# Routed expert layer, causal multi-head attention, then a second routed expert layer

A Trainium2 kernel in raw Bass, and a series of changes to it. Each change is traced through the code, then its result is given.

The kernel runs one routed expert layer, causal attention over eight head pairs, and a second routed expert layer, for 2048 tokens of width 128. TensorE fills the eight PSUM banks of `ps`; ScalarE and VectorE copy, activate and add from them, while DMA queues stage weights and head pairs through ring buffers. In `experts`, eight chunks of four experts are gathered, passed through both projections, and accumulated in banks 4 to 7; `close` ends the sums and `turn_sums` transposes them into banks 0 and 1. Weights of the first expert layer are transposed chunk by chunk by `turn_weights` into banks 4 to 6 and taken out by `copy_weights`. All order between engines comes from counted semaphores, several of which carry a head start so that the first users of a buffer pass.

## The inputs

The reference program's inputs, by name, type and shape:

~~~text
L0_attn_x: float32 [2, 1024, 128]
L0_attn_W_kv_down: float32 [128, 128]
L0_attn_W_k_up: float32 [128, 128]
L0_attn_W_v_up: float32 [128, 128]
L0_attn_W_q: float32 [128, 128]
L0_attn_W_q_rope: float32 [128, 32]
L0_attn_W_k_rope: float32 [128, 32]
L0_attn_W_o: float32 [128, 128]
L0_ffn_gate_weight: float32 [32, 128]
L0_ffn_gate_up_proj: float32 [32, 192, 128]
L0_ffn_down_proj: float32 [32, 128, 96]
~~~

## The kernel

This version passes the check below. Parts that the changes do not touch are left out, as marked.

~~~python
from contextlib import ExitStack
import numpy as np
import concourse.bass as bass
from concourse import mybir
F32 = mybir.dt.float32
F32R = mybir.dt.float32r
BF16 = mybir.dt.bfloat16
ALU = mybir.AluOpType
ACT = mybir.ActivationFunctionType
AX = mybir.AxisListType
P = 128
B, T, D = 2, 1024, 128
N = B * T
NT = N // P
TB = T // P
NH, HD, DR = 16, 8, 32
E, F, TOPK, CAP = 32, 96, 8, 128
CE = 4
NCH = E // CE
BANK = 512
NPAIR = NH // 2
ROPE3 = 3 * DR
NOPE3 = 3 * HD
ROWS = ROPE3 + NOPE3
VW = 32
SCALE = 1.0 / float(np.sqrt(HD + DR))
EPS = 1e-5
UNROUTED = 4096.0
MASKED = -1e30
LOWEST = -3e38
TAKEN = -1e38
NG = 4
TG = NT // NG
LEAST = CAP * E // TOPK // P + 1
NEAR = (LEAST + 1) * P
RING = 2
WRING = 4
STILL = LEAST - 2
HALFQ = T // BANK
STEPS = [(0, 0), (0, 1), (0, 2), (0, 3), (1, 0), (1, 1), (1, 2), (1, 3), (1, 7), (1, 6), (1, 5), (1, 4)]
EARLY = max(n for n, (j, i) in enumerate(STEPS) if j == 0 or i < BANK // P)
OPENS = [min(n for n, (jj, _) in enumerate(STEPS) if jj == j) for j in range(T // BANK)]
CLOSES = [max(n for n, (jj, _) in enumerate(STEPS) if jj == j) for j in range(T // BANK)]
NS = len(STEPS)
DIAG = [n for n, (j, i) in enumerate(STEPS) if i * P >= j * BANK]
UNITS = []
# ... lines 47 to 51 left out
EARLYU = sum(1 for u in UNITS if u[0] < BANK // P)
NU = len(UNITS)
def column(b, t):
    return (t // BANK * B + b) * BANK + t % BANK
def turn_bank(n, i):
    return WBANK[i] if n == 2 and i < RING else i % RING
def piece(c):
    return slice(column(c // HALFQ, c % HALFQ * BANK), column(c // HALFQ, c % HALFQ * BANK) + BANK)
SHARE = [4, 3, 2, 2, 4, 4, 4, 4, 2, 2, 3, 4]
LATE = OPENS[1]
TH = BANK // P
BEFORE = [sum(SHARE[:n]) for n in range(NS + 1)]
LATETURN, OLDOUT, EARLYTURN, NEWOUT = 0, 1, 4, CLOSES[0] + 2
MBANKS = 3
def quarter(n, k):
    return BEFORE[n] + SHARE[n] * k // 4
TURNPLACES = [quarter(n, 2) for n in (LATETURN, OLDOUT, EARLYTURN, NEWOUT)]
ROUND = NU + len(TURNPLACES)
def unit_place(m):
    return m + sum(1 for v in TURNPLACES if v <= m)
def turn_place(i):
    return TURNPLACES[i] + i
def ring_bank(place):
    return 7 - place % MBANKS
def out_bank(pair, j):
    return ring_bank(turn_place((3, 1)[j])) if pair + 1 + j < NPAIR else 5
NC = N // BANK
YORDER = (2, 3, 1, 0)
HORDER = (0, 2, 1, 3)
ORDER = ((0, 1, 2, 3), YORDER, HORDER)
TORDER = ((0, 1, 2, 3), YORDER, HORDER, HORDER)
WBANK = (6, 7, 2, 3)
LBANK = ((2, 7), (6, 7))
PBANK = ((2, 3), (6, 5))
VALUES = [4 * NC + 2 + 4 * g for g in range(NG)]
NOPES = [(0, 0), (1, 0), (0, 2), (1, 2), (0, 1), (1, 1), (0, 3), (1, 3)]
ASM = [(side, c, h) for side in range(2) for h in range(2) for c in range(N // BANK)]
ASMBANK = ((2, 3, 4, 5), (0, 6, 7, 2), (3, 4, 5, 1), (0, 6, 7, 2))
NB = 6
BYDVE = [3] + [k for k in range(N // BANK, len(ASM)) if k % 4 >= 2]
def asm_outs(k):
    return k + 1 - sum(1 for v in BYDVE if v <= k), sum(1 for v in BYDVE if v <= k)
def build(nc, x_in, w_kv_down, w_k_up, w_v_up, w_q, w_q_rope, w_k_rope, w_o,
          gate_weight, gate_up_proj, down_proj, squares, cos3, sin3, iota, tokinfo, out):
    ctx = ExitStack()
    def sb(name, shape, dt=F32, stack=None):
        return (stack or ctx).enter_context(nc.sbuf_tensor(name, shape, dt))
    def sem(name):
        return ctx.enter_context(nc.semaphore(name))
    def flat(a):
        return a.rearrange("p a b -> p (a b)")
# ... lines 103 to 106 left out
    with ctx:
        guT_d = nc.dram_tensor("guT_d", [NCH, P, CE * 2 * F], F32).ap()
        dnT_d = nc.dram_tensor("dnT_d", [NCH, F, CE * D], F32).ap()
        kn_d = nc.dram_tensor("kn_d", [2, NH * HD, N], F32).ap()
        qn_d = nc.dram_tensor("qn_d", [2, NH * HD, N], F32).ap()
# ... lines 112 to 183 left out
        V = sb("V", [P, NT, NH, HD], F32, att)
# ... lines 185 to 209 left out
        ps = ctx.enter_context(nc.psum_tensor("ps", [P, 8, BANK], F32))
# ... lines 211 to 267 left out
        def _(e):
# ... lines 269 to 312 left out
            def pair_step(pair, p, half):
                stage_shift(pair + 1, 1 - p, 0)
                e.wait_ge(scores_done, pair * 2 * NS + 2 * EARLY + 2)
                stage_pair(pair + RING, p, 0)
                e.wait_ge(scores_done, (pair + 1) * 2 * NS)
                stage_pair(pair + RING, p, 1)
                stage_shift(pair + 1, 1 - p, 1)
# ... lines 320 to 341 left out
        def _(e):
# ... lines 343 to 396 left out
            def stage_values(pair, p):
                e.wait_ge(pv_done, NS * (pair + 1))
                e.tensor_copy(Vst[p][:, :, :, 0:HD], V[:, :, bass.ds(pair * 2, 2), :]).then_inc(vst_ready, 1)
            def causal(pair, p):
                for n in DIAG:
                    j, kt = STEPS[n]
                    lo = kt * P - j * BANK
                    for b in range(B):
                        e.wait_ge(probs_ready, pair * 2 * NS + 2 * n + b + 1 + RING)
                        block = probs[n % RING][:, 2 * b:2 * b + 2, lo:lo + P]
                        e.affine_select(block, block, [[0, 2], [1, P]], ALU.is_ge, zero, base=0, channel_multiplier=-1).then_inc(masked, 1)
# ... lines 408 to 429 left out
            for pair in range(NPAIR):
                causal(pair, pair % RING)
            e.wait_ge(vst_ready, NPAIR)
            e.wait_ge(wo_done, 1)
            split(1)
        @blk.scalar
        def _(e):
# ... lines 437 to 441 left out
            e.wait_ge(unit_set, 1)
            def table_for(f):
                e.activation(spare[:, :], unit[:, :], f)
            table_for(ACT.Sqrt)
            def root(m, i):
                g = ORDER[m][i]
                t = slice(g * TG, (g + 1) * TG)
                e.wait_ge(var_ready, m * NG + i + 1)
                e.activation(sd[:, t], var[:, t], ACT.Sqrt).then_inc(sd_ready, 1)
            def turned_out(n, i):
                g = TORDER[n][i]
                e.wait_ge(turned, n * NG + i + 1)
                e.activation(xnT[:, g * BANK:(g + 1) * BANK], ps[:, turn_bank(n, i), :], ACT.Copy).then_inc(xnT_ready, 1)
            def first_part(k, i):
                g = ORDER[2 * k][i]
                t = slice(g * TG, (g + 1) * TG)
                e.wait_ge(xn_ready, 2 * k * NT + (i + 1) * TG)
                e.activation(xp[:, t, 0, :], xn[:, t, :], ACT.Copy).then_inc(part0, 1)
            def copy_logits(k, i):
                g = ORDER[2 * k][i]
                e.wait_ge(logits_done, k * NG + i + 1)
                e.activation(flat(lg[:, g * TG:(g + 1) * TG, :]), ps[:, LBANK[k][i % RING], g * TG * E:(g + 1) * TG * E], ACT.Copy).then_inc(lg_copied, 1)
            def second_part(k, i):
                g = ORDER[2 * k][i]
                t = slice(g * TG, (g + 1) * TG)
                e.wait_ge(rem1, k * NG + i + 1)
                e.activation(xp[:, t, 1, :], rem[i][:, :, :], ACT.Copy).then_inc(part1, 1)
            def exps(k):
                e.wait_ge(soft, 2 * (k + 1))
                e.activation(ze[:, :, :], ze[:, :, :], ACT.Exp).then_inc(exp_done, 1)
            def info_high(k):
                e.wait_ge(pr_ready, k + 1)
                e.activation(info[:, 2, :, :], pr[:, :, :], ACT.Copy).then_inc(info_step, 1)
            def info_mid(k):
                e.wait_ge(info_step, 3 * k + 2)
                e.activation(info[:, 3, :, :], wr[:, :, :], ACT.Copy).then_inc(info_step, 1)
            def experts(k):
                def gather_out(c, p):
                    e.wait_ge(gathered, k * NCH + c + 1)
                    e.wait_ge(gu_done, k * NCH + c + 1)
                    e.activation(flat(bufT[p][:, :, :]), ps[:, 0, :], ACT.Copy).then_inc(bufT_ready, 1)
                def step(c, p, h=0, first=False, last=False):
                    e.wait_ge(gu_done, k * NCH + c + 1 + RING)
                    e.wait_ge(silu_step, 2 * (k * NCH + c) + 1)
                    e.activation(flat(th[:, :, :]), ps[0:F, 1, :], ACT.Tanh, scale=0.5).then_inc(th_ready, 1)
                    if first and k == 0:
                        copy_weights(6)
                    if not last and not first:
                        gather_out(c + 1, 1 - p)
                    e.wait_ge(eo_done, k * NCH + c + 1 + RING)
                    e.wait_ge(slots_ready, k * NCH + c + 1)
                    e.wait_ge(combined, CE * (k * NCH + c + 1))
                    for q in range(CE):
                        ins = e.activation(eoh[p][:, q, :], ps[:, 1 + q // 2, q * D:(q + 1) * D], ACT.Copy, scale=wslot[p][:, q:q + 1])
                        if q % 2:
                            ins.then_inc(eoh_ready, 1)
                    if first:
                        gather_out(c + 1, 1 - p)
                        if k == 0:
                            copy_weights(7)
                info_high(k)
                gather_out(0, 0)
                info_mid(k)
                if k == 0:
                    copy_weights(5)
                step(0, 0, first=True)
                ring_loop(e, step, 1, NCH - 2)
                step(NCH - 1, 1, last=True)
                for i, j in enumerate(YORDER):
                    if j >= 1:
                        e.wait_ge(y_closed, k * (NC - 1) + i + 1)
                    else:
                        e.wait_ge(combined, ((k + 1) * NCH + RING) * CE)
                    e.activation(yT[:, j * BANK:(j + 1) * BANK], ps[:, 4 + j, :], ACT.Copy).then_inc(yT_ready, 1)
                    if k == 0 and i == 1:
                        table_for(ACT.Sqrt)
            def copy_weights(c):
                e.wait_ge(gu_turned, c + 1)
                e.activation(gus[c][:, :, :, :].rearrange("p (g e) s f -> p g (e s f)", g=2), ps[:, 4:6, 0:CE * F], ACT.Copy).then_inc(w_copied, 1)
                e.wait_ge(w_turned, c + 1)
                e.activation(flat(dns[c][:, :, :]), ps[0:F, 6, :], ACT.Copy).then_inc(w_copied, 1)
            root(0, 0)
            e.wait_ge(gate_turned, 1)
            e.activation(gateT[:, :], ps[:, 2, 0:E], ACT.Copy).then_inc(gate_copied, 1)
            root(0, 1)
            turned_out(0, 0)
            root(0, 2)
            first_part(0, 0)
            turned_out(0, 1)
            root(0, 3)
            copy_logits(0, 0)
            first_part(0, 1)
            turned_out(0, 2)
            copy_logits(0, 1)
            second_part(0, 0)
            first_part(0, 2)
            turned_out(0, 3)
            copy_logits(0, 2)
            copy_weights(0)
            first_part(0, 3)
            second_part(0, 1)
            copy_logits(0, 3)
            copy_weights(1)
            second_part(0, 2)
            table_for(ACT.Exp)
            copy_weights(2)
            second_part(0, 3)
            copy_weights(3)
            exps(0)
            copy_weights(4)
            experts(0)
            e.wait_ge(consts_in, 32)
            for c in range(NC):
                rows = slice(c * DR, (c + 1) * DR)
# ... lines 556 to 559 left out
            def compressed(i):
                c = YORDER[i]
                e.wait_ge(ckv_done, i + 1)
                e.activation(ckvT[:, c * BANK:(c + 1) * BANK], ps[:, 2 + i % RING, :], ACT.Copy).then_inc(ckvT_ready, 1)
            turned_out(1, 0)
            root(1, 2)
# ... lines 566 to 605 left out
            def copy_values(pair, j):
                e.wait_ge(pv_done, (pair + 2) * NS + CLOSES[j] + 1)
                e.wait_ge(o_turned, pair * 2 + j + 1)
                e.activation(oS[j][:, :], ps[:, 4, :], ACT.Copy).then_inc(oS_ready, 1)
            def pair_step(pair, p, half, first=False):
                if first:
                    e.wait_ge(nl_ready, 2 * NC)
                for n, (j, kt) in enumerate(STEPS):
                    lo = max(0, kt * P - j * BANK)
                    for b in range(B):
                        e.wait_ge(scores_done, pair * 2 * NS + 2 * n + b + 1)
                        if b == 0:
                            e.wait_ge(pv_done, (pair + 2) * NS + n + 1 - RING)
                        e.activation(probs[n % RING][:, 2 * b:2 * b + 2, lo:BANK], ps[:, 2 * b:2 * b + 2, lo:BANK],
                                     ACT.Exp, scale=SCALE).then_inc(probs_ready, 1)
                    if n == 0 and not first:
                        copy_values(pair - 1, 1)
# ... lines 623 to 655 left out
        def _(e):
# ... lines 657 to 680 left out
            def variance(m, i):
                t = group(ORDER[m][i])
                e.wait_ge(moments, NT * m + TG * (i + 1))
                e.tensor_scalar(var[:, t], mv[:, t, 1], EPS, None, ALU.add).then_inc(var_ready, 1)
            def norm(m, i):
                g = ORDER[m][i]
# ... lines 687 to 823 left out
            def experts(k):
# ... lines 825 to 837 left out
                def place_far(c, p):
                    with e.If(n > NEAR // P):
                        for q in range(CE):
                            if c * CE + q >= 1:
                                e.wait_ge(far_used[k], c * CE + q)
                            e.tensor_scalar(far[:, :], iota_s[:, NEAR:N], tok[p][:, q:q + 1], None, ALU.is_equal).then_inc(placed_far[k], 1)
                def place_near(c, p):
                    u = k * NCH + c
                    for q in range(CE):
                        e.wait_ge(combined, (u + 1) * CE + q + 1)
                        e.tensor_scalar(place[q][:, :], iota_s[:, 0:NEAR], tok[p][:, q:q + 1], None, ALU.is_equal).then_inc(placed, 1)
                def step(c, p):
                    u = k * NCH + c
                    last = c == NCH - 1
                    if last:
                        place_far(c - 1, 1 - p)
                        place_near(c - 1, 1 - p)
                    e.wait_ge(th_ready, u + 1)
                    e.scalar_tensor_tensor(out=flat(ga[:, :, :]), in0=flat(th[:, :, :]), scalar=1.0, in1=ps[0:F, 1, :],
                                           op0=ALU.add, op1=ALU.mult).then_inc(silu_step, 1)
                    e.wait_ge(silu_step, 2 * u + 2)
                    e.tensor_tensor(flat(hT[:, :, :]), flat(ga[:, :, :]), ps[0:F, 2, :], ALU.mult).then_inc(silu_step, 1)
                    if last:
                        place_near(c, p)
                    elif c >= 1:
                        place_far(c - 1, 1 - p)
                        place_near(c - 1, 1 - p)
                    if not last and c >= 1:
                        slots(c + 1, 1 - p)
                    if c + 2 < NCH:
                        still_hots(c + 2, p, 0, STILL - 1)
                    for q in range(CE):
                        if q % 2 == 0:
                            e.wait_ge(eoh_ready, 2 * u + q // 2 + 1)
                        ins = e.scalar_tensor_tensor(out=eol[p][:, q, :], in0=ps[:, 1 + q // 2, q * D:(q + 1) * D], scalar=wslot[p][:, q:q + 1],
                                                     in1=eoh[p][:, q, :], op0=ALU.mult, op1=ALU.subtract)
                        if q % 2:
                            ins.then_inc(eol_ready, 1)
                    if c == 0:
                        slots(1, 1)
                    if c + 2 < NCH:
                        still_hots(c + 2, p, STILL - 1)
                        more_hots(c + 2, p, n)
# ... lines 881 to 948 left out
            for k in BYDVE:
                side, c, h = ASM[k]
                e.wait_ge(asm_done, k + 1)
                e.tensor_copy((Qst, Kst)[side][0][h][0:ROWS, piece(c)], ps[0:ROWS, ASMBANK[k // NC][c], :]).then_inc(asm_dve, 1)
            def maxima(pair, first, last):
                for m in range(first, last):
                    jt, o, w, q, nq = UNITS[m]
                    s = ps[:, ring_bank(unit_place(m)), 0:nq * w]
                    to = mxh[0 if jt < TH else 1 + o // BANK][:, q:q + nq, jt % TH]
                    e.wait_ge(mscores_done, pair * NU + m + 1)
                    if nq == 1 and o + w == (jt + 1) * P:
                        if pair * NU + m >= RING:
                            e.wait_ge(mx_ready, pair * NU + m + 1)
                        e.tensor_tensor_reduce(summed[m % RING][:, 0:w], s, maskf[:, BANK - w:BANK], 1.0, LOWEST,
                                               ALU.add, ALU.max, to).then_inc(mx_ready, 1)
                    else:
                        e.tensor_reduce(to, s.rearrange("p (q k) -> p q k", k=w), AX.X, ALU.max).then_inc(mx_ready, 1)
            def shift(pair, j):
                if pair >= 1:
                    e.wait_ge(shift_in[j][(pair - 1) % RING], 32 * ((pair - 1) // RING + 1))
                e.wait_ge(mx_turned, 2 * pair + j + 2)
                e.tensor_scalar(shf[j][:, :], ps[0:4 * TH, ring_bank(turn_place((2, 0)[j])), 0:P], -1.0, None, ALU.mult).then_inc(shf_ready, 1)
            def join(pair):
                e.wait_ge(mx_ready, (pair + 1) * NU + RING)
                e.tensor_tensor(mx[:, :, :], mxh[1][:, :, :], mxh[2][:, :, :], ALU.max).then_inc(mx_joined, 1)
            def normalise(pair, j):
                u = pair * 2 + j
# ... lines 976 to 984 left out
                ins.then_inc(attn_ready, 1)
            def attend(pair, first=False, last=False):
                late, old, early, new = TURNPLACES
                if last:
                    shift(pair, 1)
                    normalise(pair - 1, 1)
                    normalise(pair, 0)
                    half_early()
                    return
                maxima(pair + 1, 0, late)
                shift(pair, 1)
                maxima(pair + 1, late, old)
                if not first:
                    normalise(pair - 1, 1)
                maxima(pair + 1, old, early)
                shift(pair + 1, 0)
                maxima(pair + 1, early, new)
                normalise(pair, 0)
                maxima(pair + 1, new, NU)
                join(pair + 1)
            e.wait_ge(mask_const, 2)
            maxima(0, 0, TURNPLACES[2])
            shift(0, 0)
            maxima(0, TURNPLACES[2], NU)
            join(0)
            for pair in range(NPAIR):
                attend(pair, first=pair == 0, last=pair == NPAIR - 1)
            route(1)
            experts(1)
            for g in range(NG):
                add(2, g)
        @blk.tensor
        def _(e):
            e.sem_inc(gu_done, RING)
            e.sem_inc(eo_done, RING)
# ... lines 1020 to 1024 left out
            e.sem_inc(o_turned, 2)
            def idle_work(bank, times):
                for _ in range(times):
                    e.matmul(ps[:, bank, :], zerosb[:, 0:P], zerosb[:, :], start=True, stop=True, skip_group_check=True)
            def turn(n, i, src, idle=0):
                g = TORDER[n][i]
                e.wait_ge(xnT_ready, n * NG + i + 1)
                idle_work(turn_bank(n, i), idle)
                if n != 2:
                    e.wait_ge(xn_ready, (n - n // 3) * NT + (i + 1) * TG)
                for q in range(TG):
                    ins = e.transpose(ps[:, turn_bank(n, i), q * P:(q + 1) * P], src[:, g * TG + q, :], ident)
                ins.then_inc(turned, 1)
            def logits(k, i, idle=1):
                g = ORDER[2 * k][i]
                if i >= RING:
                    e.wait_ge(lg_copied, k * NG + i - RING + 1)
                idle_work(LBANK[k][i % RING], idle)
                e.wait_ge(xnT_ready, 3 * k * NG + i + 1 + RING)
                for t in range(g * TG, (g + 1) * TG):
                    ins = e.matmul(ps[:, LBANK[k][i % RING], t * E:(t + 1) * E], xnT[:, t * P:(t + 1) * P], gateT[:, :], start=True, stop=True)
                ins.then_inc(logits_done, 1)
            def turn_weights(c, idle=1):
                e.wait_ge(w_copied, 2 * c + 1)
                idle_work(4, idle)
                e.wait_ge(nat_in[c % WRING], 32 * (c // WRING + 1))
                for q in range(2 * CE):
                    ins = e.transpose(ps[:, 4 + q // CE, (q % CE) * F:(q % CE + 1) * F], wgn[c % WRING][:, q, :], ident[0:F, 0:F])
                ins.then_inc(gu_turned, 1)
                e.wait_ge(w_copied, 2 * c + 2)
                for q in range(CE):
                    ins = e.transpose(ps[0:F, 6, q * D:(q + 1) * D], wdn[c % WRING][:, q, :], ident)
                ins.then_inc(w_turned, 1)
            def positions(k, i):
                g = ORDER[2 * k][i]
                e.wait_ge(routed, k * NG + i + 1)
                own, rest = PBANK[k]
                if g == 0:
                    e.wait_ge(lg_copied, k * NG + 3)
                    e.matmul(ps[:, own, 0:TG * E], beforeb[:, :], flat(maskb[:, 0:TG, :]), start=True, stop=False, skip_group_check=True)
                    for t in range(TG - 1):
                        ins = e.matmul(ps[:, own, (t + 1) * E:TG * E].rearrange("p (t e) -> p t e", e=E), onesb[:, :],
                                       maskb[:, t:t + 1, :].broadcast_to([P, TG - 1 - t, E]), start=False, stop=t == TG - 2, skip_group_check=True)
                    ins.then_inc(pos_done, 1)
                    e.matmul(ps[:, rest, TG * E:], zerosb[:, 0:P], zerosb[:, TG * E:], start=True, stop=False, skip_group_check=True)
                else:
                    e.matmul(ps[:, rest, g * TG * E:(g + 1) * TG * E], beforeb[:, :], flat(maskb[:, g * TG:(g + 1) * TG, :]), start=False, stop=False, skip_group_check=True)
                for t in range(g * TG, (g + 1) * TG):
                    to = max(t + 1, TG)
                    if to < NT:
                        ins = e.matmul(ps[:, rest, to * E:].rearrange("p (t e) -> p t e", e=E), onesb[:, :],
                                       maskb[:, t:t + 1, :].broadcast_to([P, NT - to, E]), start=False, stop=t == NT - 2, skip_group_check=True)
                if g == NG - 1:
                    ins.then_inc(pos_done, 1)
            def experts(k):
# ... lines 1080 to 1082 left out
                def index(c, p, t, first=False, last=False):
                    for q in range(CE):
                        ins = e.matmul(ps[:, 3, q * 8:q * 8 + 5], onehot[p][:, bass.ds(t, 1), q, :].rearrange("p o c -> p (o c)"),
                                       info[:, :, bass.ds(t, 1), c * CE + q].rearrange("p w a -> p (w a)"),
                                       start=first and q == 0, stop=last, skip_group_check=True)
                    if last:
                        ins.then_inc(indexed, 1)
# ... lines 1090 to 1098 left out
                def gather_still(c, p, with_index=True):
                    u = k * NCH + c
                    e.wait_ge(bufT_ready, u + 1)
                    e.wait_ge(idx_ready, u + 1)
                    e.wait_ge(split_done, k * NG + 1)
                    for t in range(STILL):
                        e.wait_ge(still_ready, u * STILL + t + 1)
                        gather_tile(c, p, t, with_index, first=t == 0)
                def gather_more(c, p, with_index=True):
# ... lines 1108 to 1111 left out
                    gather_tile(c, p, n - 1, with_index, last=True)
                def find(c, p):
                    e.wait_ge(info_ready, k + 1)
                    e.wait_ge(idx_ready, k * NCH + c + 1)
                    for t in range(STILL):
                        index(c, p, t, first=t == 0)
                    with e.Fori(STILL, n - 1) as t:
                        index(c, p, t)
                    index(c, p, n - 1, last=True)
                def turn_sums(i):
                    e.wait_ge(yT_ready, k * NC + i + 1)
                    e.wait_ge(added, 2 * k * NG + i + 1)
                    for q in range(TG):
                        t = YORDER[i] * TG + q
                        ins = e.transpose(ps[:, i % RING, q * D:(q + 1) * D], yT[:, t * P:(t + 1) * P], ident)
                    ins.then_inc(y_turned, 1)
                def close(p):
                    for j in (2, 3):
                        e.matmul(ps[:, 4 + j, :], zerosb[:, 0:P], zerosb[:, :], start=False, stop=True, skip_group_check=True).then_inc(y_closed, 1)
                    turn_sums(0)
                    for q in range(CE):
                        e.wait_ge(eol_ready, 2 * ((k + 1) * NCH + 1) - (q < 2))
                        e.wait_ge(placed, ((k + 1) * NCH - 1 + RING) * CE + q + 1)
                        for w in (eoh, eol):
                            ins = e.matmul(ps[:, 5, 0:NEAR - BANK], w[p][:, q, :], place[q][:, BANK:NEAR], start=False,
                                           stop=q == CE - 1 and w is eol, skip_group_check=True)
                    ins.then_inc(y_closed, 1)
                    turn_sums(1)
                    for q in range(CE):
                        for w in (eoh, eol):
                            ins = e.matmul(ps[:, 4, :], w[p][:, q, :], place[q][:, 0:BANK], start=False,
                                           stop=q == CE - 1 and w is eol, skip_group_check=True)
                        ins.then_inc(combined, 1)
                    for i in range(2, NG):
                        turn_sums(i)
                def combine(c, p):
                    u = k * NCH + c
                    if c < NCH - 1:
                        e.wait_ge(eol_ready, 2 * (u + 1) + 1)
                    with e.If(n > NEAR // P):
                        e.wait_ge(eol_ready, 2 * (u + 2))
                        for q in range(CE):
                            e.wait_ge(placed_far[k], c * CE + q + 1)
                            for w in (eoh, eol):
                                for o, m in ((NEAR, 256), (2 * BANK, BANK), (3 * BANK, BANK)):
                                    ins = e.matmul(ps[:, 4 + o // BANK, o % BANK:o % BANK + m], w[p][:, q, :], far[:, o - NEAR:o - NEAR + m],
                                                   start=False, stop=False, skip_group_check=True)
                            ins.then_inc(far_used[k], 1)
                    if c == NCH - 1:
                        close(p)
                        return
                    e.wait_ge(eol_ready, 2 * (u + 2))
                    for q in range(CE):
                        e.wait_ge(placed, (u + RING) * CE + q + 1)
                        for w in (eoh, eol):
                            for o, m in ((0, BANK), (BANK, 256)):
                                ins = e.matmul(ps[:, 4 + o // BANK, 0:m], w[p][:, q, :], place[q][:, o:o + m],
                                               start=False, stop=False, skip_group_check=True)
                        ins.then_inc(combined, 1)
                def step(c, p):
                    u = k * NCH + c
                    e.wait_ge(bufT_ready, u + 2)
                    if k == 0:
                        e.wait_ge(w_copied, 2 * c + 4)
                    elif c >= RING:
                        e.wait_ge(w_back[c - RING], 32)
                    e.wait_ge(eol_ready, 2 * (u + 1))
                    for half, bank in ((0, 1), (1, 2)):
                        for q in range(CE):
                            ins = e.matmul(ps[0:F, bank, q * CAP:(q + 1) * CAP], gus[c][:, q, half, :], bufT[p][:, q, :], start=True, stop=True)
                    ins.then_inc(gu_done, 1)
                    if c == 0:
                        if k == 0:
                            turn_weights(6)
                        find(0, 0)
                    if c + 1 < NCH:
                        gather_still(c + 1, 1 - p)
                        if c >= 1:
                            gather_more(c + 1, 1 - p)
                    else:
                        combine(c - 1, 1 - p)
                    e.wait_ge(silu_step, 2 * u + 3)
                    for q in range(CE):
                        ins = e.matmul(ps[:, 1 + q // 2, q * D:(q + 1) * D], hT[:, q, :], dns[c][:, q, :], start=True, stop=True)
                    ins.then_inc(eo_done, 1)
                    if c == 0:
                        gather_more(1, 1)
                        if k == 0:
                            turn_weights(7)
                            e.wait_ge(w_copied, 2 * NCH + 2)
                        open_sums()
                    elif c < NCH - 1:
                        combine(c - 1, 1 - p)
                e.wait_ge(nact_ready, k + 1)
                n = e.value_load(nact[0:1, 0:1], min_val=LEAST, max_val=NT)
                gather_still(0, 0, with_index=False)
                gather_more(0, 0, with_index=False)
                if k == 0:
                    turn_weights(5)
                for c in range(NCH):
                    step(c, c % RING)
                combine(NCH - 1, 1)
            e.wait_ge(memsets, 2)
            idle_work(7, 12)
            e.wait_ge(consts_in, 32)
            e.wait_ge(gate_in, 16)
            e.transpose(ps[:, 2, 0:E], gate_n[:, :], ident[0:E, 0:E]).then_inc(gate_turned, 1)
            turn(0, 0, xn, 4)
            turn(0, 1, xn, 3)
            e.wait_ge(gate_copied, 1)
            logits(0, 0)
            turn_weights(0)
            turn(0, 2, xn, 1)
            logits(0, 1)
            turn(0, 3, xn, 2)
            logits(0, 2)
            logits(0, 3)
            e.wait_ge(bf_consts, 1)
            positions(0, 0)
            turn_weights(1)
            positions(0, 1)
            turn_weights(2)
            positions(0, 2)
            turn_weights(3)
            positions(0, 3)
            turn_weights(4)
# ... lines 1238 to 1243 left out
            def compress(i):
                c = YORDER[i]
                e.wait_ge(xnT_ready, NG + i + 1 + RING)
                if i >= RING:
                    e.wait_ge(ckvT_ready, i - 1)
                e.matmul(ps[:, 2 + i % RING, :], wat[:, 0, :], xnT[:, c * BANK:(c + 1) * BANK], start=True, stop=True).then_inc(ckv_done, 1)
            turn(1, 0, xn)
# ... lines 1251 to 1262 left out
            def rope(side):
                src = (xnT, ckvT)[side]
                for v, w in enumerate((wrope, wswap)):
                    for c in range(NC):
                        ins = e.matmul(ps[c * DR:(c + 1) * DR, 4 + 2 * side + v, :], w[:, 1 - side, :], src[:, c * BANK:(c + 1) * BANK],
                                       start=True, stop=True, skip_group_check=True)
                ins.then_inc(rope_done, 1)
            def low(side):
                src = (xnT, ckvT)[side]
                for c in range(NC):
                    ins = e.matmul(ps[c * DR:(c + 1) * DR, side, :], wat[:, (3, 1)[side], 0:DR], src[:, c * BANK:(c + 1) * BANK],
                                   start=True, stop=True, skip_group_check=True)
                ins.then_inc(low_done, 1)
# ... lines 1276 to 1306 left out
            def values(g):
                e.wait_ge(nw_ready, NC + g + 1)
                for q in range(TG):
                    t = TG * g + q
                    ins = e.matmul(ps[:, g, q * P:(q + 1) * P], ckvT[:, t * P:(t + 1) * P], wat[:, 2, :], start=True, stop=True)
                ins.then_inc(v_done, 1)
            def beside(m):
                if m % 2 == 0 and m // 2 < 2 * NC:
                    nope(m // 2)
                if m in VALUES:
                    values(VALUES.index(m))
            e.wait_ge(xnT_ready, 2 * NG + RING)
            rope(0)
            low(0)
            e.wait_ge(ckvT_ready, NC)
            low(1)
            rope(1)
            for r in range(len(ASM) // NC):
                if r == 1:
                    idle_work(0, 5)
                assemble(r)
            def bank_free(pair, place):
                if place < 0:
                    pair, place = pair - 1, place + ROUND
# ... lines 1331 to 1345 left out
                else:
                    e.wait_ge(mx_ready, pair * NU + place - sum(1 for v in turns if v < place) + 1 + RING)
            def maxima(pair, first, last, with_values=False):
                p, half = pair % RING, pair // RING
                for m in range(first, last):
                    jt, o, w, q0, nq = UNITS[m]
                    if m == 0 and pair == 1:
                        e.wait_ge(rope_copied, 4 * NC)
                    if m == 0:
                        e.wait_ge(stage_in[0][p], 128 * (half + 1))
                    elif m == EARLYU:
                        e.wait_ge(stage_in[1][p], 128 * (half + 1))
                    bank = ring_bank(unit_place(m))
                    bank_free(pair, unit_place(m) - MBANKS)
                    covered = nq > 1
                    if covered:
                        e.matmul(ps[:, bank, :].rearrange("p (q k) -> p q k", k=w), identb[:, :],
                                 maskQw[:, 2 * P - w:2 * P].unsqueeze(1).broadcast_to([P, nq, w]), start=True, stop=False, skip_group_check=True)
                    for i in range(nq):
                        h, b = (q0 + i) // B, (q0 + i) % B
                        ins = e.matmul(ps[:, bank, i * w:(i + 1) * w], Qst[p][h][0:ROWS, column(b, jt * P):column(b, jt * P) + P],
                                       Kst[p][h][0:ROWS, column(b, o):column(b, o) + w], start=not covered,
                                       stop=True, skip_group_check=True)
                    ins.then_inc(mscores_done, 1)
                    if with_values:
                        beside(m)
            def turn_maxima(pair, j):
                place = turn_place((2, 0)[j])
                if j == 0:
                    e.wait_ge(mx_ready, pair * NU + EARLYU + RING)
                    bank_free(pair, place - MBANKS)
                else:
# ... lines 1378 to 1380 left out
                e.transpose(ps[0:4 * TH, ring_bank(place), 0:P], (mxh[0], mx)[j][:, :, :].rearrange("p q t -> p (q t)"), ident).then_inc(mx_turned, 1)
            def scores(pair, n, unit=None):
                p = pair % RING
                j, kt = STEPS[n]
                lo = max(0, kt * P - j * BANK)
                for b in range(B):
                    e.wait_ge(probs_ready, pair * 2 * NS + 2 * n + b + 1)
                    for h in range(2):
                        ins = e.matmul(ps[:, 2 * b + h, lo:BANK], Kst[p][h][0:ROWS + 1, column(b, kt * P):column(b, kt * P) + P],
# ... lines 1390 to 1394 left out
                        unit(n - 1, b)
            maxima(0, 0, TURNPLACES[2], with_values=True)
            turn_maxima(0, 0)
            maxima(0, TURNPLACES[2], NU - 4, with_values=True)
            e.wait_ge(v_ready, NG)
            e.wait_ge(ones_in, 16 * 2 * RING)
            e.wait_ge(shift_in[0][0], 32)
            scores(0, 0)
            maxima(0, NU - 4, NU)
            e.wait_ge(vst_const, 2 * RING)
            def turn_out(pair, j):
                u = pair * 2 + j
                e.wait_ge(oS_ready, u + 1 + 2)
                if pair + 1 + j < NPAIR:
                    bank_free(pair + 1 + j, turn_place((3, 1)[j]) - MBANKS)
                else:
                    e.wait_ge(shf_ready, 2 * NPAIR + 1)
                    e.wait_ge(attn_ready, u + 2)
                for q in range(4):
# ... lines 1414 to 1416 left out
                g = HORDER[i]
                e.wait_ge(xnT_ready, 2 * NG + i + 1 + RING)
                for t in range(g * TG, (g + 1) * TG):
                    ins = e.matmul(ps[:, WBANK[i], (t - g * TG) * D:(t - g * TG + 1) * D], xnT[:, t * P:(t + 1) * P], wat[:, 4, :], start=True, stop=True)
                ins.then_inc(wo_done, 1)
            def pair_step(pair, first=False, last=False):
                p, half = pair % RING, pair // RING
                e.wait_ge(vst_ready, pair + 1)
                def unit(n, k):
                    if not last:
                        maxima(pair + 1, quarter(n, k), quarter(n, k + 1))
                def weighted(n):
                    j, kt = STEPS[n]
                    lo = max(0, kt * P - j * BANK)
                    e.wait_ge(probs_ready, pair * 2 * NS + 2 * n + 2 + RING)
                    if n in DIAG:
                        e.wait_ge(masked, pair * B * len(DIAG) + B * (DIAG.index(n) + 1))
                    if n == OPENS[j]:
                        e.wait_ge(oS_ready, pair * 2 + j + 2)
                    for q in range(4):
# ... lines 1437 to 1441 left out
                for n in range(NS):
# ... lines 1443 to 1451 left out
                    if last and n == NS - 3:
                        e.wait_ge(attn_ready, 2 * NPAIR + 1)
                        for i in range(RING):
                            turn(2, i, attn)
# ... lines 1456 to 1473 left out
            idle_work(1, 2)
            e.wait_ge(attn_ready, 2 * NPAIR + 2)
            for i in range(RING, NG):
                turn(2, i, attn)
            for i in range(RING, NG):
                project_out(i)
            turn(3, 0, xn, 2)
            turn(3, 1, xn, 2)
            logits(1, 0, 1)
            logits(1, 1, 1)
            turn(3, 2, xn, 4)
            turn(3, 3, xn, 12)
            logits(1, 2, 2)
            logits(1, 3, 1)
            positions(1, 0)
            positions(1, 1)
            idle_work(0, 2)
            positions(1, 2)
            idle_work(0, 4)
            positions(1, 3)
            idle_work(0, 8)
            experts(1)
_INS = ['L0_attn_x', 'L0_attn_W_kv_down', 'L0_attn_W_k_up', 'L0_attn_W_v_up', 'L0_attn_W_q', 'L0_attn_W_q_rope',
        'L0_attn_W_k_rope', 'L0_attn_W_o', 'L0_ffn_gate_weight', 'L0_ffn_gate_up_proj', 'L0_ffn_down_proj']
def constants():
    a = np.arange(P)
    before = (a[:, None] < a[None, :]).astype(np.float32)
    masked = np.float32(MASKED)
    squares = np.stack([np.eye(P, dtype=np.float32), before, masked * before.T, masked * before])
    inv_freq = np.float32(1.0) / np.power(np.float32(10000.0), np.arange(0, DR, 2, dtype=np.float32) / np.float32(DR))
    angle = (np.arange(T, dtype=np.float32)[None, :] * inv_freq.astype(np.float32)[:, None]).astype(np.float32)
    c, s = np.cos(angle), np.sin(angle)
    return {
        "squares": squares.astype(np.float32),
        "cos3": np.tile(np.concatenate([c, c]), (3, 1)).astype(np.float32),
        "sin3": np.tile(np.concatenate([-s, s]), (3, 1)).astype(np.float32),
# ... lines 1510 to 1512 left out
def kernel(**inputs):
# ... lines 1514 to 1518 left out
    for name, a in {**given, **constants()}.items():
        arrays[f"in_{name}"] = a
        args.append(nc.dram_tensor(f"in_{name}", a.shape, mybir.dt.from_np(a.dtype), kind="ExternalInput").ap())
    args.append(nc.dram_tensor("out_0", (B, T, D), F32, kind="ExternalOutput").ap())
# ... lines 1523 to 1526 left out
~~~

## The check

Each version is built for the chip and then run in the instruction-level simulator with its race detector on. The run must end, and the outputs must be finite and agree with the reference within bounds. A version can fail by a data race (a PSUM bank conflict among them), a semaphore race, a deadlock, NaN or inf, wrong values, a read of memory that it has not written, or a refusal by the build. The simulator fills memory that was never written with NaN and refuses most reads of bytes that still belong to an earlier tile.

## Change 1, to the kernel above

This one passes the check and is taken as given; a later change starts from it.

~~~diff
--- before.py
+++ after.py
@@ -58,10 +58,11 @@
 def piece(c):
     return slice(column(c // HALFQ, c % HALFQ * BANK), column(c // HALFQ, c % HALFQ * BANK) + BANK)
 SHARE = [4, 3, 2, 2, 4, 4, 4, 4, 2, 2, 3, 4]
+AHEAD = SHARE[NS - 1]
 LATE = OPENS[1]
 TH = BANK // P
-BEFORE = [sum(SHARE[:n]) for n in range(NS + 1)]
-LATETURN, OLDOUT, EARLYTURN, NEWOUT = 0, 1, 4, CLOSES[0] + 2
+BEFORE = [AHEAD + sum(SHARE[:n]) for n in range(NS + 1)]
+LATETURN, OLDOUT, EARLYTURN, NEWOUT = 0, 1, 3, CLOSES[0] + 2
 MBANKS = 3
 def quarter(n, k):
     return BEFORE[n] + SHARE[n] * k // 4
@@ -991,7 +992,7 @@
                     normalise(pair, 0)
                     half_early()
                     return
-                maxima(pair + 1, 0, late)
+                maxima(pair + 1, AHEAD, late)
                 shift(pair, 1)
                 maxima(pair + 1, late, old)
                 if not first:
@@ -1002,11 +1003,14 @@
                 normalise(pair, 0)
                 maxima(pair + 1, new, NU)
                 join(pair + 1)
+                if pair + 2 < NPAIR:
+                    maxima(pair + 2, 0, AHEAD)
             e.wait_ge(mask_const, 2)
             maxima(0, 0, TURNPLACES[2])
             shift(0, 0)
             maxima(0, TURNPLACES[2], NU)
             join(0)
+            maxima(1, 0, AHEAD)
             for pair in range(NPAIR):
                 attend(pair, first=pair == 0, last=pair == NPAIR - 1)
             route(1)
@@ -1316,9 +1320,9 @@
                 if m in VALUES:
                     values(VALUES.index(m))
             e.wait_ge(xnT_ready, 2 * NG + RING)
+            e.wait_ge(ckvT_ready, NC)
             rope(0)
             low(0)
-            e.wait_ge(ckvT_ready, NC)
             low(1)
             rope(1)
             for r in range(len(ASM) // NC):
@@ -1401,6 +1405,7 @@
             e.wait_ge(shift_in[0][0], 32)
             scores(0, 0)
             maxima(0, NU - 4, NU)
+            maxima(1, 0, AHEAD)
             e.wait_ge(vst_const, 2 * RING)
             def turn_out(pair, j):
                 u = pair * 2 + j
@@ -1423,8 +1428,11 @@
                 p, half = pair % RING, pair // RING
                 e.wait_ge(vst_ready, pair + 1)
                 def unit(n, k):
+                    a, b = quarter(n, k), quarter(n, k + 1)
                     if not last:
-                        maxima(pair + 1, quarter(n, k), quarter(n, k + 1))
+                        maxima(pair + 1, a, min(b, NU))
+                    if pair + 2 < NPAIR and b > NU:
+                        maxima(pair + 2, max(a, NU) - NU, b - NU)
                 def weighted(n):
                     j, kt = STEPS[n]
                     lo = max(0, kt * P - j * BANK)
@@ -1482,16 +1490,17 @@
             logits(1, 0, 1)
             logits(1, 1, 1)
             turn(3, 2, xn, 4)
-            turn(3, 3, xn, 12)
+            turn(3, 3, xn, 2)
             logits(1, 2, 2)
-            logits(1, 3, 1)
+            logits(1, 3, 2)
+            idle_work(0, 2)
             positions(1, 0)
+            idle_work(0, 2)
             positions(1, 1)
             idle_work(0, 2)
             positions(1, 2)
-            idle_work(0, 4)
+            idle_work(0, 2)
             positions(1, 3)
-            idle_work(0, 8)
             experts(1)
 _INS = ['L0_attn_x', 'L0_attn_W_kv_down', 'L0_attn_W_k_up', 'L0_attn_W_v_up', 'L0_attn_W_q', 'L0_attn_W_q_rope',
         'L0_attn_W_k_rope', 'L0_attn_W_o', 'L0_ffn_gate_weight', 'L0_ffn_gate_up_proj', 'L0_ffn_down_proj']
~~~

## Change 2, on top of change 1

This one passes the check and is taken as given; some later changes start from it.

~~~diff
--- before.py
+++ after.py
@@ -1320,9 +1320,9 @@
                 if m in VALUES:
                     values(VALUES.index(m))
             e.wait_ge(xnT_ready, 2 * NG + RING)
-            e.wait_ge(ckvT_ready, NC)
             rope(0)
             low(0)
+            e.wait_ge(ckvT_ready, NC)
             low(1)
             rope(1)
             for r in range(len(ASM) // NC):
@@ -1490,17 +1490,16 @@
             logits(1, 0, 1)
             logits(1, 1, 1)
             turn(3, 2, xn, 4)
-            turn(3, 3, xn, 2)
+            turn(3, 3, xn, 12)
             logits(1, 2, 2)
-            logits(1, 3, 2)
-            idle_work(0, 2)
+            logits(1, 3, 1)
             positions(1, 0)
-            idle_work(0, 2)
             positions(1, 1)
             idle_work(0, 2)
             positions(1, 2)
-            idle_work(0, 2)
+            idle_work(0, 4)
             positions(1, 3)
+            idle_work(0, 8)
             experts(1)
 _INS = ['L0_attn_x', 'L0_attn_W_kv_down', 'L0_attn_W_k_up', 'L0_attn_W_v_up', 'L0_attn_W_q', 'L0_attn_W_q_rope',
         'L0_attn_W_k_rope', 'L0_attn_W_o', 'L0_ffn_gate_weight', 'L0_ffn_gate_up_proj', 'L0_ffn_down_proj']
~~~

## Change 3, to the kernel above

~~~diff
--- before.py
+++ after.py
@@ -1128,7 +1128,6 @@
                 def close(p):
                     for j in (2, 3):
                         e.matmul(ps[:, 4 + j, :], zerosb[:, 0:P], zerosb[:, :], start=False, stop=True, skip_group_check=True).then_inc(y_closed, 1)
-                    turn_sums(0)
                     for q in range(CE):
                         e.wait_ge(eol_ready, 2 * ((k + 1) * NCH + 1) - (q < 2))
                         e.wait_ge(placed, ((k + 1) * NCH - 1 + RING) * CE + q + 1)
@@ -1136,18 +1135,17 @@
                             ins = e.matmul(ps[:, 5, 0:NEAR - BANK], w[p][:, q, :], place[q][:, BANK:NEAR], start=False,
                                            stop=q == CE - 1 and w is eol, skip_group_check=True)
                     ins.then_inc(y_closed, 1)
-                    turn_sums(1)
+                    turn_sums(0)
                     for q in range(CE):
                         for w in (eoh, eol):
                             ins = e.matmul(ps[:, 4, :], w[p][:, q, :], place[q][:, 0:BANK], start=False,
                                            stop=q == CE - 1 and w is eol, skip_group_check=True)
                         ins.then_inc(combined, 1)
-                    for i in range(2, NG):
+                    for i in range(1, NG):
                         turn_sums(i)
                 def combine(c, p):
                     u = k * NCH + c
-                    if c < NCH - 1:
-                        e.wait_ge(eol_ready, 2 * (u + 1) + 1)
+                    e.wait_ge(eol_ready, 2 * (u + 1) + 1)
                     with e.If(n > NEAR // P):
                         e.wait_ge(eol_ready, 2 * (u + 2))
                         for q in range(CE):
~~~

The change issues turn_sums(0) after the bank 5 matmuls of close and turn_sums(1) after the bank 4 matmuls, and makes combine wait on eol_ready for the last chunk too. Two things are to be checked: whether the last chunk's eol_ready count can be reached without work the tensor engine has yet to issue, and whether yT_ready, y_turned and added still pair each turn_sums with its bank.

VectorE raises `eol_ready` twice per chunk, and the first `step` asks for 2 before any exists, so two counts are a head start. For chunk 7, `2 * (u + 1) + 1` is the half q = 0, 1, the same count that `close` asks for at `q < 2`. To reach it, VectorE needs `place_near` of chunk 7, which waits for `combined` from chunk 6, and the `eoh` copies, which wait for `eo_done`. In its last `step`, TensorE issues `combine(c - 1, 1 - p)` and the `dns` matmuls before `combine(NCH - 1, 1)`. ScalarE's `y_closed` waits stand behind its own last `step`. The count therefore needs nothing that TensorE has yet to issue.

`turn_sums` runs once each for 0, 1, 2, 3, so `y_turned` count i + 1 is block `YORDER[i]` in bank `i % RING`. The `yT_ready` counts 1 and 2 follow the zero matmuls, 3 the bank 5 matmuls and 4 the last `combined`, each issued before the call that asks. The `added` waits rise by one beside banks 0, 1, 0, 1. Bank 1 is entered after the full `eol_ready` wait, when chunk 7's products there have been read.

Verdict: it passes the check.

Result: the version passed the check.

## Change 4, on top of change 2

~~~diff
--- before.py
+++ after.py
@@ -1140,18 +1140,17 @@
                             ins = e.matmul(ps[:, 5, 0:NEAR - BANK], w[p][:, q, :], place[q][:, BANK:NEAR], start=False,
                                            stop=q == CE - 1 and w is eol, skip_group_check=True)
                     ins.then_inc(y_closed, 1)
-                    turn_sums(1)
+                    turn_sums(0)
                     for q in range(CE):
                         for w in (eoh, eol):
                             ins = e.matmul(ps[:, 4, :], w[p][:, q, :], place[q][:, 0:BANK], start=False,
                                            stop=q == CE - 1 and w is eol, skip_group_check=True)
                         ins.then_inc(combined, 1)
-                    for i in range(2, NG):
+                    for i in range(1, NG):
                         turn_sums(i)
                 def combine(c, p):
                     u = k * NCH + c
-                    if c < NCH - 1:
-                        e.wait_ge(eol_ready, 2 * (u + 1) + 1)
+                    e.wait_ge(eol_ready, 2 * (u + 1) + 1)
                     with e.If(n > NEAR // P):
                         e.wait_ge(eol_ready, 2 * (u + 2))
                         for q in range(CE):
~~~

The change turns the turn_sums(1) call after the bank 5 matmuls into turn_sums(0), keeps the earlier turn_sums(0), starts the final loop at 1, and makes combine wait on eol_ready for every chunk. Two things are to be checked: whether the last chunk's eol_ready wait can be met at that point, and whether each y_turned increment stands for the block its reader takes it for.

For chunk 7, `2 * (u + 1) + 1` is the count after the `eol` half q = 0, 1, which `close` also asks for at `q < 2`. TensorE has issued `combine(c - 1, 1 - p)` and the last `dns` matmuls by then, and ScalarE and VectorE need no more to raise it. The wait can be met.

`close` now calls `turn_sums(0)` after the zero matmuls and again after the bank 5 matmuls, then 1, 2 and 3. Both calls of index 0 write bank 0, and both ask for `yT_ready` at `k * NC + 1` and `added` at `2 * k * NG + 1`, which the first call already had. The first `y_turned` increment hands bank 0 to VectorE's residual add. Between the calls stand only eight bank 5 matmuls, whose waits on `eol_ready` and `placed` say nothing of that add.

The second call's transposes therefore write bank 0 unordered against VectorE's read, the collision described in the Trainium skill, "PSUM — Partial Sum Buffer". The second increment would also pass for bank 1, but its reader comes behind the first add, so bank 0 breaks first.

Verdict: it fails with a data race.

Result: the version failed with a data race.

~~~text
PsumBankConflict: PSUM bank conflict (core 0): DVE READ(ps) and the earlier PE WRITE(ps) both use PSUM bank 0, partitions 0-31, and nothing orders them: the earlier instruction is PE instruction #701 and engine DVE is only synchronized with PE instructions through #689. Two engines may not access one 2048-byte PSUM bank within the same 32-partition quadrant at the same time, reads included and whether or not their bytes overlap (here partitions 0-127 on PE and 0-127 on DVE): the bank is one single-ported RAM per partition and the hardware does not arbitrate. On trn2 the NEFF runs to completion and NRT reports TRAINIUM_NC_ERROR_TYPE_PSUM_COLLISION (NRT_EXEC_COMPLETED_WITH_ERR, code 1004), a colliding read can return corrupted data and a colliding Activation or DVE write is mostly dropped; measured for every pairing of a PE write, an Activation read or write and a DVE read or write in one block, clean across quadrants and across banks. Order the two with a semaphore wait, or put them on different banks. (neuron-cc's scheduler fences such pairs, in a pass concourse does not run; Tile serializes the accesses to each PSUM bank.)
[cut]
~~~

## Change 5, on top of change 2

~~~diff
--- before.py
+++ after.py
@@ -453,6 +453,13 @@
                 g = TORDER[n][i]
                 e.wait_ge(turned, n * NG + i + 1)
                 e.activation(xnT[:, g * BANK:(g + 1) * BANK], ps[:, turn_bank(n, i), :], ACT.Copy).then_inc(xnT_ready, 1)
+            def transposed(n, after=None):
+                for g in range(NG):
+                    turned_out(n, g)
+                    if after and g >= 1:
+                        after(g - 1)
+                if after:
+                    after(NG - 1)
             def first_part(k, i):
                 g = ORDER[2 * k][i]
                 t = slice(g * TG, (g + 1) * TG)
@@ -486,6 +493,7 @@
                     e.wait_ge(silu_step, 2 * (k * NCH + c) + 1)
                     e.activation(flat(th[:, :, :]), ps[0:F, 1, :], ACT.Tanh, scale=0.5).then_inc(th_ready, 1)
                     if first and k == 0:
+                        copy_weights(5)
                         copy_weights(6)
                     if not last and not first:
                         gather_out(c + 1, 1 - p)
@@ -504,7 +512,7 @@
                 gather_out(0, 0)
                 info_mid(k)
                 if k == 0:
-                    copy_weights(5)
+                    copy_weights(4)
                 step(0, 0, first=True)
                 ring_loop(e, step, 1, NCH - 2)
                 step(NCH - 1, 1, last=True)
~~~

The change adds an uncalled helper transposed, calls copy_weights(4) where experts(0) called copy_weights(5), and calls copy_weights(5) in the first step before copy_weights(6). Two things are to be checked: whether banks 4 to 6 hold chunk 4, unwritten by turn_weights, whenever copy_weights(4) reads them, and whether each w_copied count that turn_weights and step wait for stands for the copy they need.

ScalarE now calls `copy_weights(4)` after `exps(0)` and again after `info_mid(k)`. `step` takes `2 * c + 4` of `w_copied` for both copies of chunk `c`, so two counts are a head start, and the first `copy_weights(4)` brings it to 12. `turn_weights(5)` asks for 11 and 12, so from then on TensorE may fill banks 4 to 6 with chunk 5, right behind `gather_more(0, 0)`.

The second `copy_weights(4)` asks `gu_turned` for 5, which `turn_weights(4)` gave. Before it, `gather_out(0, 0)` waited for `gathered`, which orders ScalarE behind the gather only, the point from which TensorE goes on to `turn_weights(5)`. So the read of `ps[:, 4:6, 0:CE * F]` into `gus[4]` meets transposes of `wgn[1]` writing bank 4, with no wait between them: a PSUM bank conflict.

The repeated call also raises `w_copied` to 14. `turn_weights(6)` takes 13 and 14 for the copy of chunk 5, and could overwrite the banks before `copy_weights(5)` reads. It follows `turn_weights(5)` on TensorE, so the first conflict is met first. `transposed` is never called.

Verdict: it fails with a data race.

Result: the version failed with a data race.

~~~text
PsumBankConflict: PSUM bank conflict (core 0): Activation READ(ps) and the earlier PE WRITE(ps) both use PSUM bank 4, partitions 0-31, and nothing orders them: the earlier instruction is PE instruction #172 and engine Activation is only synchronized with PE instructions through #167. Two engines may not access one 2048-byte PSUM bank within the same 32-partition quadrant at the same time, reads included and whether or not their bytes overlap (here partitions 0-127 on PE and 0-127 on Activation): the bank is one single-ported RAM per partition and the hardware does not arbitrate. On trn2 the NEFF runs to completion and NRT reports TRAINIUM_NC_ERROR_TYPE_PSUM_COLLISION (NRT_EXEC_COMPLETED_WITH_ERR, code 1004), a colliding read can return corrupted data and a colliding Activation or DVE write is mostly dropped; measured for every pairing of a PE write, an Activation read or write and a DVE read or write in one block, clean across quadrants and across banks. Order the two with a semaphore wait, or put them on different banks. (neuron-cc's scheduler fences such pairs, in a pass concourse does not run; Tile serializes the accesses to each PSUM bank.)
[cut]
~~~
